# A change to a kernel

A Trainium2 kernel in Tile for eight cores. Each change is traced through the code before it is run; then its result is given, and at the end why.

## The inputs

From the reference program:

~~~python
kernel_name = 'mk_xattn_seq_d1_seqx_r2_d6ad87'
~~~

The reference program's inputs, by name, type and shape, before any split over the cores:

~~~text
x: bfloat16 [4, 2048, 640]
ctx_2048: bfloat16 [4, 77, 1024]
fside_S_0: bfloat16 [2048]
L0_xattn_W_q: bfloat16 [640, 640]
L0_xattn_W_k: bfloat16 [1024, 640]
L0_xattn_W_v: bfloat16 [1024, 640]
L0_xattn_W_k_ip: bfloat16 [1024, 640]
L0_xattn_W_v_ip: bfloat16 [1024, 640]
L0_xattn_W_out: bfloat16 [640, 640]
L0_xattn_b_out: bfloat16 [640]
~~~

## The kernel

This version passes the check below.

~~~python
from contextlib import ExitStack
import numpy as np
import concourse.bass as bass
from concourse import mybir
from concourse.kernels.custom_comms import collective as chip_collective
from concourse.libnrt import PhysicalAddress, get_dma_mask_from_physical, logical_to_physical_core_id
BF = mybir.dt.bfloat16
F32 = mybir.dt.float32
ALU = mybir.AluOpType
ACTF = mybir.ActivationFunctionType
AX = mybir.AxisListType
H, D, C, E, T, NIP = 20, 32, 640, 1024, 73, 4
CT = T + NIP
G = 5
EPS2 = 1e-24
LNS = 2.0 ** 18
SCALE = 32 ** -0.5
ROWS = 1024
GX = T + 5
CHUNKS = [(0, 384), (384, 384), (768, 256)]
NMAX = 384
Z_LO, Z_HI, Q_HI = 0.5, 2.0 ** 15, 2.0 ** 45
def input_shard_spec():
    ab = ("core_a", "core_b")
    return {
        "x": (ab, "hbm", None),
        "ctx_2048": (ab, None, None),
        "fside_S_0": ("hbm",),
    }
def kernel(tc, ins, outs):
    nc = tc.nc
    out = outs[0]
    x = ins["x"].rearrange("a s c -> (a s) c")
    ctx = ins["ctx_2048"].rearrange("a t e -> (a t) e")
    mask = ins["fside_S_0"]
    wq_d, wk_d, wv_d = ins["L0_xattn_W_q"], ins["L0_xattn_W_k"], ins["L0_xattn_W_v"]
    wki_d, wvi_d = ins["L0_xattn_W_k_ip"], ins["L0_xattn_W_v_ip"]
    wo_d, bo_d = ins["L0_xattn_W_out"], ins["L0_xattn_b_out"]
    NT = ROWS // 128
    of = out.rearrange("b s c -> (b s) c").rearrange("(r t p) c -> p r t c", r=8, p=128)
    with (
        tc.sbuf_pool(name="const", bufs=1) as cp,
        tc.sbuf_pool(name="work", bufs=2) as wp,
        tc.psum_pool(name="ps", bufs=2) as pp,
    ):
        early = ExitStack()
        ep = early.enter_context(tc.sbuf_pool(name="early", bufs=1, side="right"))
        nc.scalar.preload_act_table_set("natural_log_exp_and_others")
        xn = cp.tile([128, NT, C], BF, name="xn")
        xv = x.rearrange("(t p) c -> p t c", p=128)
        ctxn = cp.tile([CT, E], BF, name="ctxn")
        wq = cp.tile([128, 5, C], BF, name="wq")
        wk = ep.tile([128, 8, C], BF, name="wk")
        wki = ep.tile([128, 8, C], BF, name="wki")
        wv = ep.tile([128, 8, C], BF, name="wv")
        wvi = ep.tile([128, 8, C], BF, name="wvi")
        wo = cp.tile([128, 5, C], BF, name="wo")
        bb = cp.tile([128, C], BF, name="bb")
        mk = cp.tile([128, NT], BF, name="mk")
        def wview(w):
            return w.rearrange("(k p) c -> p k c", p=128)
        T0 = CHUNKS[0][1] // 128
        nc.sync.dma_start(out=xn[:, 0:T0], in_=xv[:, 0:T0])
        nc.sync.dma_start(out=ctxn[:], in_=ctx)
        nc.sync.dma_start(out=wq[:], in_=wview(wq_d))
        nc.sync.dma_start(out=wk[:], in_=wview(wk_d))
        nc.sync.dma_start(out=xn[:, T0:NT], in_=xv[:, T0:NT])
        nc.sync.dma_start(out=wki[:], in_=wview(wki_d))
        nc.sync.dma_start(out=wvi[:], in_=wview(wvi_d))
        nc.sync.dma_start(out=wv[:], in_=wview(wv_d))
        nc.sync.dma_start(out=wo[:], in_=wview(wo_d))
        nc.sync.dma_start(out=bb[:], in_=bo_d[:].unsqueeze(0).broadcast_to([128, C]))
        nc.sync.dma_start(out=mk[:], in_=mask[:].rearrange("(t p) -> p t", p=128), allow_slow_non_contiguous=True)
        def select(t, pattern, base, fill, op, mult=1):
            nc.gpsimd.affine_select(out=t, in_=t, pattern=pattern, compare_op=op, fill=fill, base=base, channel_multiplier=mult)
        ident = cp.tile([128, 128], BF, name="ident")
        nc.gpsimd.memset(ident[:], 0.0)
        select(ident[:], [[-1, 128]], 0, 1.0, ALU.not_equal)
        ones = cp.tile([128, T], BF, name="ones")
        nc.gpsimd.memset(ones[:], 1.0)
        pick = cp.tile([GX, 6], BF, name="pick")
        nc.gpsimd.memset(pick[:], 0.0)
        select(pick[:], [[-1, 6]], -72, 1.0, ALU.not_equal)
        nc.gpsimd.memset(pick[:, 0:1], 1.0)
        select(pick[:, 0:1], [[0, 1]], 72, 0.0, ALU.is_ge, mult=-1)
        eb = [cp.tile([128, H, NMAX], BF, name=f"eb{i}") for i in range(2)]
        two_ones = float(np.frombuffer(np.uint32(0x3F803F80).tobytes(), np.float32)[0])
        def ones_rows(e_):
            for g in range(G):
                nc.gpsimd.memset(e_[64:96, 4 * g : 4 * g + 4].bitcast(F32), two_ones)
        ones_rows(eb[0])
        hm = cp.tile([80, H, D], BF, name="hm")
        nc.gpsimd.memset(hm[:], 1.0)
        select(hm[:], [[-4, H], [0, D]], 0, 0.0, ALU.is_ge)
        select(hm[:], [[4, H], [0, D]], 3, 0.0, ALU.is_ge, mult=-1)
        ones_rows(eb[1])
        selrb = cp.tile([100, H, D], BF, name="selrb")
        nc.gpsimd.memset(selrb[:], 0.0)
        select(selrb[:], [[-1, H], [0, D]], -80, 1.0, ALU.not_equal)
        mkf = cp.tile([128, NT], F32, name="mkf")
        selm = cp.tile([128, G, T], BF, name="selm")
        nc.gpsimd.memset(selm[:], 0.0)
        for j in range(4):
            select(selm[:], [[-1, G], [0, T]], -32 * j, 1.0, ALU.not_equal)
        negm = cp.tile([128, 2, 4, 32], BF, name="negm")
        nc.gpsimd.memset(negm[:], 0.0)
        nhalf = cp.tile([128, 2 * H], F32, name="nhalf")
        nc.gpsimd.memset(nhalf[:], -0.5)
        zst = cp.tile([128, 3, len(CHUNKS)], F32, name="zst")
        safe = cp.tile([128, 4], F32, name="safe")
        safes = cp.tile([128, 8], F32, name="safes")
        onef = cp.tile([128, 1], F32, name="onef")
        nc.gpsimd.memset(onef[:], 1.0)
        bad = cp.tile([1, 1], mybir.dt.int32, name="bad")
        cT = cp.tile([128, 8, CT], BF, name="cT")
        cipr = cp.tile([128, 8, H, NIP], BF, name="cipr")
        cip2 = cp.tile([128, 8, NIP], BF, name="cip2")
        gx = cp.tile([T, GX], BF, name="gx")
        nip = cp.tile([T, NIP], F32, name="nip")
        kT = cp.tile([128, G, T], BF, name="kT")
        kib = cp.tile([128, G, 4, NIP], BF, name="kib")
        vsb = cp.tile([T, C], BF, name="vsb")
        vib = cp.tile([80, H, D], BF, name="vib")
        def mbank(dt=F32, n=512):
            return pp.tile([128, n], dt, name="mb", tag="m", bufs=3)
        def ctx_unit():
            pst = pp.tile([128, 8, 80], BF, name="pst", tag="m", bufs=3)
            for k in range(8):
                nc.tensor.transpose(pst[:, k, 0:CT], ctxn[:, 128 * k : 128 * k + 128], ident[0:CT, 0:CT])
            nc.vector.tensor_copy(out=cT[:], in_=pst[:, :, 0:CT])
            nc.vector.tensor_tensor(out=cip2[:], in0=cT[:, :, T:CT], in1=cT[:, :, T:CT], op=ALU.mult)
        def gram_unit():
            psg = mbank()
            for k in range(8):
                nc.tensor.matmul(psg[0:T, 0:CT], cT[:, k, 0:T], cT[:, k, :], start=(k == 0), stop=(k == 7))
            psn = mbank()
            for k in range(8):
                nc.tensor.matmul(psn[0:T, 0:NIP], ones[:, 0:T], cip2[:, k, :], start=(k == 0), stop=(k == 7))
            nc.vector.tensor_scalar(out=nip[:], in0=psn[0:T, 0:NIP], scalar1=EPS2, scalar2=None, op0=ALU.max)
            nc.scalar.activation(out=nip[:], in_=nip[:], func=ACTF.Ln, scale=LNS)
            nc.scalar.activation(out=nip[:], in_=nip[:], func=ACTF.Exp, scale=-0.5)
            nc.vector.tensor_copy(out=gx[:, 0:T], in_=psg[0:T, 0:T])
            nc.vector.scalar_tensor_tensor(out=gx[:, T:CT], in0=psg[0:T, T:CT], scalar=0.5 * LNS, in1=nip[:], op0=ALU.mult, op1=ALU.mult)
            nc.vector.memset(gx[:, CT:GX], 1.0)
        def k_unit(g):
            ps = mbank()
            for k in range(8):
                nc.tensor.matmul(ps[:, 0:T], wk[:, k, 128 * g : 128 * g + 128], cT[:, k, 0:T], start=(k == 0), stop=(k == 7))
            nc.vector.tensor_scalar(out=kT[:, g], in0=ps[:, 0:T], scalar1=SCALE, scalar2=None, op0=ALU.mult)
        def ki_unit():
            nc.vector.tensor_copy(out=cipr[:], in_=cT[:, :, T:CT].unsqueeze(2).to_broadcast([128, 8, H, NIP]))
            nc.vector.memset(kib[:], 0.0)
            ps = mbank()
            for g in range(G):
                for k in range(8):
                    nc.tensor.matmul(ps[:, 4 * g : 4 * g + 4], wki[:, k, 128 * g : 128 * g + 128], cT[:, k, T:CT], start=(k == 0), stop=(k == 7))
            psv = ps[:, 0 : 4 * G].rearrange("p (g n) -> p g n", n=NIP)
            for j in range(4):
                nc.vector.tensor_scalar(out=kib[32 * j : 32 * j + 32, :, j, :], in0=psv[32 * j : 32 * j + 32], scalar1=SCALE, scalar2=None, op0=ALU.mult)
        def vi_unit(hf):
            ps2 = mbank()
            for k in range(8):
                nc.tensor.matmul(ps2[0:80, 0:320], cipr[:, k].rearrange("p h n -> p (h n)"), wvi[:, k, 320 * hf : 320 * hf + 320], start=(k == 0), stop=(k == 7))
            nc.vector.tensor_tensor(
                out=vib[:, 10 * hf : 10 * hf + 10],
                in0=ps2[0:80, 0:320].rearrange("p (h d) -> p h d", d=D),
                in1=hm[:, 10 * hf : 10 * hf + 10],
                op=ALU.mult,
            )
        def v_unit(hf):
            ps2 = mbank()
            for k in range(8):
                nc.tensor.matmul(ps2[0:T, 0:320], cT[:, k, 0:T], wv[:, k, 320 * hf : 320 * hf + 320], start=(k == 0), stop=(k == 7))
            nc.scalar.copy(out=vsb[:, 320 * hf : 320 * hf + 320], in_=ps2[0:T, 0:320])
        def flag_unit():
            nc.vector.tensor_reduce(out=safe[:, 0:1], in_=zst[:, 0], axis=AX.X, op=ALU.min)
            nc.vector.tensor_reduce(out=safe[:, 1:2], in_=zst[:, 1], axis=AX.X, op=ALU.max)
            nc.vector.tensor_reduce(out=safe[:, 2:3], in_=zst[:, 2], axis=AX.X, op=ALU.max)
            nc.vector.tensor_scalar(out=safe[:, 0:1], in0=safe[:, 0:1], scalar1=Z_LO, scalar2=None, op0=ALU.is_ge)
            nc.vector.scalar_tensor_tensor(out=safe[:, 0:1], in0=safe[:, 1:2], scalar=Z_HI, in1=safe[:, 0:1], op0=ALU.is_le, op1=ALU.mult)
            nc.vector.scalar_tensor_tensor(out=safe[:, 3:4], in0=safe[:, 2:3], scalar=Q_HI, in1=safe[:, 0:1], op0=ALU.is_le, op1=ALU.mult)
        def flag_send():
            cc = late_s["cc"]
            cc.remote_dma_broadcast_einops(safes[:], safe[:, 3:4], remote_sem=cc.sems[NT], repeat="R p f -> S p (R f)")
        def flag_recv():
            cc = late_s["cc"]
            cc.wait_inc(cc.sems[NT], 16, acquire=[safes[:]])
            ps = mbank()
            nc.tensor.matmul(ps[0:1, 0:8], onef[:], safes[:], start=True, stop=True)
            tot = wp.tile([1, 1], F32, name="tot", bufs=1)
            nc.vector.tensor_reduce(out=tot[:], in_=ps[0:1, 0:8], axis=AX.X, op=ALU.add)
            nc.vector.tensor_scalar(out=bad[:], in0=tot[:], scalar1=1024.0, scalar2=None, op0=ALU.not_equal)
        NCH = len(CHUNKS)
        S = [dict() for _ in range(NCH)]
        def x_unit(ci, c):
            t0, n = CHUNKS[ci]
            if c == 0:
                S[ci]["xT"] = wp.tile([128, 5, NMAX], BF, name="xT", bufs=1)
                S[ci]["qT"] = wp.tile([128, 5, NMAX], BF, name="qT")
            xT = S[ci]["xT"]
            ps = mbank(BF)
            for t in range(n // 128):
                nc.tensor.transpose(ps[:, 128 * t : 128 * t + 128], xn[:, t0 // 128 + t, 128 * c : 128 * c + 128], ident[:])
            if ci == 0 and c % 2:
                nc.vector.tensor_copy(out=xT[:, c, 0:n], in_=ps[:, 0:n])
            else:
                nc.scalar.copy(out=xT[:, c, 0:n], in_=ps[:, 0:n])
        def q_unit(ci, g):
            t0, n = CHUNKS[ci]
            ps = mbank()
            for k in range(5):
                nc.tensor.matmul(ps[:, 0:n], wq[:, k, 128 * g : 128 * g + 128], S[ci]["xT"][:, k, 0:n], start=(k == 0), stop=(k == 4))
            nc.scalar.copy(out=S[ci]["qT"][:, g, 0:n], in_=ps[:, 0:n])
        def e_score(ci, p):
            t0, n = CHUNKS[ci]
            g, j0 = p // 2, 2 * (p % 2)
            ps = pp.tile([128, 2, 512], F32, name="pss", tag="s", bufs=1)
            for a in range(2):
                r = slice(32 * (j0 + a), 32 * (j0 + a) + 32)
                nc.tensor.matmul(ps[0:T, a, 0:n], kT[r, g], S[ci]["qT"][r, g, 0:n], start=True, stop=True)
            h = 4 * g + j0
            nc.scalar.activation(out=eb[ci % 2][0:T, h : h + 2, 0:n], in_=ps[0:T, :, 0:n], func=ACTF.Exp)
        def e_gram(ci, p):
            t0, n = CHUNKS[ci]
            e = eb[ci % 2]
            ws = []
            for a in range(2):
                h = 2 * p + a
                pg = pp.tile([128, 512], F32, name="pge", tag="ge", bufs=2)
                nc.tensor.matmul(pg[0:GX, 0:n], gx[:], e[0:T, h, 0:n], start=True, stop=True)
                w = wp.tile([GX, NMAX], BF, name="w", bufs=4)
                nc.vector.tensor_tensor(out=w[:, 0:n], in0=pg[0:GX, 0:n], in1=e[0:GX, h, 0:n], op=ALU.mult)
                ws.append(w)
            S[ci]["w", p] = ws
        def e_pick(ci, p):
            t0, n = CHUNKS[ci]
            tt = n // 128
            if p == 0:
                S[ci]["pw"] = pp.tile([128, 512], F32, name="pw", tag="wo", bufs=1)
            pwv = S[ci]["pw"][:, 0 : tt * 120].rearrange("p (t h s) -> p t h s", t=tt, h=H)
            for a, w in enumerate(S[ci].pop(("w", p))):
                for t in range(tt):
                    nc.tensor.matmul(pwv[:, t, 2 * p + a], w[:, 128 * t : 128 * t + 128], pick[:], start=True, stop=True)
        def ip_units(ci):
            t0, n = CHUNKS[ci]
            tt = n // 128
            tt0 = t0 // 128
            th = tt * H
            d = {}
            bc = [128, th, NIP]
            def u1():
                d["ws"] = ws = wp.tile([128, 4 * H, 6], F32, name="ws")
                nc.scalar.copy(out=ws[:, 0:th], in_=S[ci]["pw"][:, 0 : th * 6].rearrange("p (m s) -> p m s", s=6))
                nc.vector.tensor_reduce(out=zst[:, 0, ci : ci + 1], in_=ws[:, 0:th, 5], axis=AX.X, op=ALU.min)
                nc.vector.tensor_reduce(out=zst[:, 1, ci : ci + 1], in_=ws[:, 0:th, 5], axis=AX.X, op=ALU.max)
                nc.vector.tensor_reduce(out=zst[:, 2, ci : ci + 1], in_=ws[:, 0:th, 0], axis=AX.X, op=ALU.max)
                d["q"], d["ec"], d["z"] = ws[:, 0:th, 0], ws[:, 0:th, 1:5], ws[:, 0:th, 5]
                d["psi"] = psi = mbank()
                for t in range(tt):
                    for g in range(G):
                        nc.tensor.matmul(
                            psi[:, 80 * t + 16 * g : 80 * t + 16 * g + 16],
                            S[ci]["qT"][:, g, 128 * t : 128 * t + 128],
                            kib[:, g].rearrange("p j n -> p (j n)"),
                            start=True, stop=True,
                        )
                d["pa"] = wp.tile([128, 4, 128], BF, name="pa")
                z2 = wp.tile([128, 4 * H], F32, name="z2")
                zm = wp.tile([128, 4 * H], F32, name="zm")
                d["z2"], d["zm"] = z2[:, 0:th], zm[:, 0:th]
                nc.gpsimd.tensor_tensor(out=d["z2"], in0=d["z"], in1=d["z"], op=ALU.mult)
                nc.gpsimd.tensor_tensor(
                    out=d["zm"].rearrange("p (t h) -> p t h", h=H),
                    in0=d["z"].rearrange("p (t h) -> p t h", h=H),
                    in1=mkf[:, tt0 : tt0 + tt].unsqueeze(2).to_broadcast([128, tt, H]), op=ALU.mult)
            def u2():
                rz = wp.tile([128, 4 * H], F32, name="rz")
                nc.vector.scalar_tensor_tensor(out=d["z2"], in0=d["z2"], scalar=EPS2, in1=d["q"], op0=ALU.mult, op1=ALU.max)
                nc.scalar.activation(out=d["z2"], in_=d["z2"], func=ACTF.Ln, scale=LNS)
                nc.scalar.activation(out=d["z2"], in_=d["z2"], func=ACTF.Exp, scale=-0.5)
                nc.vector.reciprocal(out=rz[:, 0:th], in_=d["z"])
                nc.gpsimd.tensor_copy(out=d["pa"][:, 0:tt, 80:100], in_=rz[:, 0:th].rearrange("p (t h) -> p t h", h=H))
            def u3():
                rs = wp.tile([128, 4 * H], F32, name="rs")
                fu = wp.tile([128, 4 * H, NIP], F32, name="fu")
                d["rs"], fv = rs[:, 0:th], fu[:, 0:th]
                d["fv"] = fv
                nc.vector.tensor_tensor(out=fv, in0=d["ec"], in1=d["z2"].unsqueeze(2).to_broadcast(bc), op=ALU.mult)
                nc.vector.tensor_tensor(out=fv, in0=d["psi"][:, 0 : th * NIP].rearrange("p (m n) -> p m n", n=NIP), in1=fv, op=ALU.add)
                nc.vector.tensor_reduce(out=d["rs"], in_=fv, axis=AX.X, op=ALU.max)
                nc.vector.tensor_tensor(out=fv, in0=fv, in1=d["rs"].unsqueeze(2).to_broadcast(bc), op=ALU.subtract)
                nc.scalar.activation(out=fv, in_=fv, func=ACTF.Exp)
            def u4():
                fv, rs = d["fv"], d["rs"]
                nc.vector.tensor_reduce(out=rs, in_=fv, axis=AX.X, op=ALU.add)
                nc.vector.reciprocal(out=rs, in_=rs)
                nc.vector.tensor_tensor(out=rs, in0=rs, in1=d["zm"], op=ALU.mult)
                nc.vector.tensor_tensor(
                    out=d["pa"][:, 0:tt, 0:80].rearrange("p t (h n) -> p t h n", n=NIP),
                    in0=fv.rearrange("p (t h) n -> p t h n", h=H),
                    in1=rs.rearrange("p (t h) -> p t h", h=H).unsqueeze(3).to_broadcast([128, tt, H, NIP]),
                    op=ALU.mult)
            def u5():
                pt_ = mbank(BF)
                for t in range(tt):
                    nc.tensor.transpose(pt_[0:100, 128 * t : 128 * t + 128], d["pa"][:, t, 0:100], ident[:])
                pt = wp.tile([100, NMAX], BF, name="pt")
                nc.scalar.copy(out=pt[:, 0:n], in_=pt_[0:100, 0:n])
                S[ci]["pt"] = pt
            return [u1, u2, u3, u4, u5]
        def a_unit(ci, g):
            t0, n = CHUNKS[ci]
            if g == 0:
                S[ci]["aT"] = wp.tile([128, G, NMAX], BF, name="aT")
            pt, e, aT = S[ci]["pt"], eb[ci % 2], S[ci]["aT"]
            pr = mbank()
            nc.tensor.matmul(pr[:, 0:n], selrb[:, 4 * g : 4 * g + 4].rearrange("p h d -> p (h d)"), pt[:, 0:n], start=True, stop=True)
            pv = mbank()
            nc.tensor.matmul(pv[:, 0:n], vib[:, 4 * g : 4 * g + 4].rearrange("p h d -> p (h d)"), pt[0:80, 0:n], start=True, stop=False, skip_group_check=True)
            for j in range(4):
                h = 4 * g + j
                nc.tensor.matmul(pv[32 * j : 32 * j + 32, 0:n], vsb[:, 32 * h : 32 * h + 32], e[0:T, h, 0:n], start=False, stop=(j == 3), skip_group_check=True)
            rb = wp.tile([128, NMAX], BF, name="rb")
            nc.scalar.copy(out=rb[:, 0:n], in_=pr[:, 0:n])
            nc.vector.tensor_tensor(out=aT[:, g, 0:n], in0=pv[:, 0:n], in1=rb[:, 0:n], op=ALU.mult)
        obs = {}
        def o_unit(ci, t, hf):
            t0, n = CHUNKS[ci]
            ti = t0 // 128 + t
            if hf == 0:
                ob = wp.tile([128, C], BF, name="ob", bufs=4)
                xb = wp.tile([128, C], F32, name="xb", bufs=2)
                nc.gpsimd.tensor_tensor(out=xb[:], in0=xn[:, ti], in1=bb[:], op=ALU.add)
                obs[ti] = ob, xb
            ob, xb = obs[ti]
            ps = mbank()
            cs = slice(320 * hf, 320 * hf + 320)
            aT = S[ci]["aT"]
            for k in range(5):
                nc.tensor.matmul(ps[:, 0:320], aT[:, k, 128 * t : 128 * t + 128], wo[:, k, cs], start=(k == 0), stop=(k == 4))
            nc.vector.tensor_tensor(out=ob[:, cs], in0=ps[:, 0:320], in1=xb[:, cs], op=ALU.add)
            if hf == 1:
                send(ti, ob)
        late_s = {}
        def send(ti, ob):
            everys, cc = late_s["everys"], late_s["cc"]
            ev = everys[ti]
            for arm in tc.SwitchCoreId([mybir.EngineType.Pool, mybir.EngineType.SP], n=256):
                me = arm.logical % 8
                root = arm.logical - me
                dst = logical_to_physical_core_id(root, arm.node_id_4, trn_type="TRN2")
                if me == 0:
                    if ti == 0:
                        cc.wait_entry_barrier(synchronizes=[everys[0][:]])
                    inc = 0
                    for r in range(1, 8):
                        p2 = logical_to_physical_core_id(root + r, arm.node_id_4, trn_type="TRN2")
                        inc += bin(get_dma_mask_from_physical(p2, dst)).count("1")
                    nc.sync.dma_start(out=of[:, 0, ti, :], in_=ob[:])
                    cc.wait_inc(cc.sems[ti], inc, acquire=[ev[:]])
                    nc.sync.dma_start(out=of[:, 1:8, ti, :], in_=ev[:])
                else:
                    pa_ = PhysicalAddress.from_phys(dst, node_id=arm.node_id_4)
                    cc.remote_dma(
                        ev[:, me - 1, :], ob[:], remote_sem=cc.sems[ti], pid=pa_.pnc, routing_id=pa_.rid,
                        dma_engine_mask=get_dma_mask_from_physical(arm.pa.phys, dst),
                    )
        NS = 256
        def exact_chunk(c0, mine):
            t0, tt = c0, NS // 128
            th = tt * H
            e = eb[0]
            xT = wp.tile([128, 5, NMAX], BF, name="xT", bufs=1)
            qT = wp.tile([128, 5, NMAX], BF, name="qT")
            for c in range(5):
                ps = mbank(BF)
                for t in range(tt):
                    nc.tensor.transpose(ps[:, 128 * t : 128 * t + 128], xn[:, t0 // 128 + t, 128 * c : 128 * c + 128], ident[:])
                nc.scalar.copy(out=xT[:, c, 0:NS], in_=ps[:, 0:NS])
            for g in range(G):
                ps = mbank()
                for k in range(5):
                    nc.tensor.matmul(ps[:, 0:NS], wq[:, k, 128 * g : 128 * g + 128], xT[:, k, 0:NS], start=(k == 0), stop=(k == 4))
                nc.scalar.copy(out=qT[:, g, 0:NS], in_=ps[:, 0:NS])
            for t in range(tt):
                for j in range(4):
                    ps = mbank()
                    for g in range(G):
                        nc.tensor.matmul(
                            ps[:, T * g : T * g + T], qT[32 * j : 32 * j + 32, g, 128 * t : 128 * t + 128], kT[32 * j : 32 * j + 32, g],
                            start=True, stop=True)
                    nc.vector.tensor_reduce(
                        out=negm[:, t, j, 0:G], in_=ps[:, 0 : G * T].rearrange("p (g t) -> p g t", t=T),
                        axis=AX.X, op=ALU.max, negate=True)
            ps = mbank(BF)
            for t in range(tt):
                nc.tensor.transpose(ps[:, 128 * t : 128 * t + 128], negm[:, t].rearrange("p j s -> p (j s)"), ident[:])
            mT = wp.tile([128, NS], BF, name="mT", bufs=1)
            nc.vector.tensor_copy(out=mT[:], in_=ps[:, 0:NS])
            pw = pp.tile([128, 512], F32, name="pw", tag="wo", bufs=1)
            pwv = pw[:, 0 : tt * 120].rearrange("p (t h s) -> p t h s", t=tt, h=H)
            for h in range(H):
                g, r = h // 4, slice(32 * (h % 4), 32 * (h % 4) + 32)
                ps = mbank()
                nc.tensor.matmul(ps[0:T, 0:NS], kT[r, g], qT[r, g, 0:NS], start=True, stop=False)
                nc.tensor.matmul(ps[0:T, 0:NS], selm[r, g], mT[r, 0:NS], start=False, stop=True)
                nc.scalar.activation(out=e[0:T, h, 0:NS], in_=ps[0:T, 0:NS], func=ACTF.Exp)
                pg = pp.tile([128, 512], F32, name="pge", tag="ge", bufs=2)
                nc.tensor.matmul(pg[0:GX, 0:NS], gx[:], e[0:T, h, 0:NS], start=True, stop=True)
                w = wp.tile([GX, NMAX], BF, name="w", bufs=4)
                nc.vector.tensor_tensor(out=w[:, 0:NS], in0=pg[0:GX, 0:NS], in1=e[0:GX, h, 0:NS], op=ALU.mult)
                for t in range(tt):
                    nc.tensor.matmul(pwv[:, t, h], w[:, 128 * t : 128 * t + 128], pick[:], start=True, stop=True)
            ws = wp.tile([128, 4 * H, 6], F32, name="ws")
            nc.scalar.copy(out=ws[:, 0:th], in_=pw[:, 0 : th * 6].rearrange("p (m s) -> p m s", s=6))
            q_, ec, z = ws[:, 0:th, 0], ws[:, 0:th, 1:5], ws[:, 0:th, 5]
            psi = mbank()
            for t in range(tt):
                for g in range(G):
                    nc.tensor.matmul(
                        psi[:, 80 * t + 16 * g : 80 * t + 16 * g + 16], qT[:, g, 128 * t : 128 * t + 128],
                        kib[:, g].rearrange("p j n -> p (j n)"), start=True, stop=True)
            pa = wp.tile([128, 4, 128], BF, name="pa")
            z2 = wp.tile([128, 4 * H], F32, name="z2")[:, 0:th]
            zm = wp.tile([128, 4 * H], F32, name="zm")[:, 0:th]
            rs = wp.tile([128, 4 * H], F32, name="rs")[:, 0:th]
            fv = wp.tile([128, 4 * H, NIP], F32, name="fu")[:, 0:th]
            bc = [128, th, NIP]
            nc.vector.tensor_tensor(out=z2, in0=z, in1=z, op=ALU.mult)
            nc.vector.scalar_tensor_tensor(out=z2, in0=z2, scalar=EPS2, in1=q_, op0=ALU.mult, op1=ALU.max)
            nc.gpsimd.tensor_tensor(out=z2, in0=z2, in1=nhalf[:, 0:th], op=ALU.pow)
            nc.vector.tensor_scalar(out=z2, in0=z2, scalar1=LNS ** -0.5, scalar2=None, op0=ALU.mult)
            nc.vector.tensor_tensor(
                out=zm.rearrange("p (t h) -> p t h", h=H), in0=z.rearrange("p (t h) -> p t h", h=H),
                in1=mkf[:, t0 // 128 : t0 // 128 + tt].unsqueeze(2).to_broadcast([128, tt, H]), op=ALU.mult)
            nc.vector.reciprocal(out=rs, in_=z)
            nc.vector.tensor_copy(out=pa[:, 0:tt, 80:100], in_=rs.rearrange("p (t h) -> p t h", h=H))
            nc.vector.tensor_tensor(out=fv, in0=ec, in1=z2.unsqueeze(2).to_broadcast(bc), op=ALU.mult)
            nc.vector.tensor_tensor(out=fv, in0=psi[:, 0 : th * NIP].rearrange("p (m n) -> p m n", n=NIP), in1=fv, op=ALU.add)
            nc.vector.tensor_reduce(out=rs, in_=fv, axis=AX.X, op=ALU.max)
            nc.vector.tensor_tensor(out=fv, in0=fv, in1=rs.unsqueeze(2).to_broadcast(bc), op=ALU.subtract)
            nc.scalar.activation(out=fv, in_=fv, func=ACTF.Exp)
            nc.vector.tensor_reduce(out=rs, in_=fv, axis=AX.X, op=ALU.add)
            nc.vector.reciprocal(out=rs, in_=rs)
            nc.vector.tensor_tensor(out=rs, in0=rs, in1=zm, op=ALU.mult)
            nc.vector.tensor_tensor(
                out=pa[:, 0:tt, 0:80].rearrange("p t (h n) -> p t h n", n=NIP), in0=fv.rearrange("p (t h) n -> p t h n", h=H),
                in1=rs.rearrange("p (t h) -> p t h", h=H).unsqueeze(3).to_broadcast([128, tt, H, NIP]), op=ALU.mult)
            pt_ = mbank(BF)
            for t in range(tt):
                nc.tensor.transpose(pt_[0:100, 128 * t : 128 * t + 128], pa[:, t, 0:100], ident[:])
            pt = wp.tile([100, NMAX], BF, name="pt")
            nc.scalar.copy(out=pt[:, 0:NS], in_=pt_[0:100, 0:NS])
            aT = wp.tile([128, G, NMAX], BF, name="aT")
            for g in range(G):
                pr = mbank()
                nc.tensor.matmul(pr[:, 0:NS], selrb[:, 4 * g : 4 * g + 4].rearrange("p h d -> p (h d)"), pt[:, 0:NS], start=True, stop=True)
                pv = mbank()
                nc.tensor.matmul(pv[:, 0:NS], vib[:, 4 * g : 4 * g + 4].rearrange("p h d -> p (h d)"), pt[0:80, 0:NS], start=True, stop=False, skip_group_check=True)
                for j in range(4):
                    h = 4 * g + j
                    nc.tensor.matmul(pv[32 * j : 32 * j + 32, 0:NS], vsb[:, 32 * h : 32 * h + 32], e[0:T, h, 0:NS], start=False, stop=(j == 3), skip_group_check=True)
                rb = wp.tile([128, NMAX], BF, name="rb")
                nc.scalar.copy(out=rb[:, 0:NS], in_=pr[:, 0:NS])
                nc.vector.tensor_tensor(out=aT[:, g, 0:NS], in0=pv[:, 0:NS], in1=rb[:, 0:NS], op=ALU.mult)
            for t in range(tt):
                ti = t0 // 128 + t
                ob = wp.tile([128, C], BF, name="ob", bufs=4)
                xb = wp.tile([128, C], F32, name="xb", bufs=2)
                nc.vector.tensor_tensor(out=xb[:], in0=xn[:, ti], in1=bb[:], op=ALU.add)
                for hf in range(2):
                    ps = mbank()
                    cs = slice(320 * hf, 320 * hf + 320)
                    for k in range(5):
                        nc.tensor.matmul(ps[:, 0:320], aT[:, k, 128 * t : 128 * t + 128], wo[:, k, cs], start=(k == 0), stop=(k == 4))
                    nc.vector.tensor_tensor(out=ob[:, cs], in0=ps[:, 0:320], in1=xb[:, cs], op=ALU.add)
                nc.sync.dma_start(out=mine[128 * ti : 128 * ti + 128], in_=ob[:])
        mine_d = nc.dram_tensor("mine_d", [ROWS, C], BF)
        all_d = nc.dram_tensor("all_d", [8 * ROWS, C], BF)
        def exact():
            for c0 in range(0, ROWS, NS):
                exact_chunk(c0, mine_d)
            chip_collective(tc, "AllGather", ALU.bypass, [list(range(8))], [mine_d[:]], [all_d[:]])
            nc.sync.dma_start(out=out.rearrange("b s c -> (b s) c"), in_=all_d[:])
        def P(f, *a):
            return lambda: f(*a)
        ET = mybir.EngineType
        with ExitStack() as late, tc.manual_schedule(engines={ET.PE, ET.Activation, ET.DVE}):
            for c in range(5):
                x_unit(0, c)
            ctx_unit()
            gram_unit()
            for g in range(G):
                q_unit(0, g)
            for g in range(G):
                k_unit(g)
            nc.gpsimd.tensor_copy(out=mkf[:], in_=mk[:])
            def go_late():
                early.close()
                lp = late.enter_context(tc.sbuf_pool(name="late", bufs=1, side="right"))
                late_s["everys"] = everys = [lp.tile([128, 7, C], BF, name=f"every{t}") for t in range(NT)]
                late_s["cc"] = late.enter_context(
                    tc.collective(replica_groups=[list(range(8))], shared_outs=[ev[:] for ev in everys] + [safes[:]], sems=NT + 1))
            slots = [(ci, p) for ci in range(NCH) for p in range(10)]
            fill = {ci: [] for ci in range(NCH)}
            for ci in range(NCH):
                n = CHUNKS[ci][1]
                fl = fill[ci]
                ip = ip_units(ci - 1) if ci else []
                nxt = []
                if ci + 1 < NCH:
                    nxt = [P(x_unit, ci + 1, c) for c in range(5)] + [P(q_unit, ci + 1, g) for g in range(G)]
                if ci == 0:
                    fl += nxt[0:5] + [ki_unit] + nxt[5:] + [P(vi_unit, 0), P(vi_unit, 1), P(v_unit, 0), P(v_unit, 1), go_late]
                else:
                    late_units = [P(a_unit, ci - 1, g) for g in range(G)]
                    late_units += [P(o_unit, ci - 1, t, hf) for t in range(CHUNKS[ci - 1][1] // 128) for hf in range(2)]
                    k = 0
                    for u in ip:
                        fl.append(u)
                        fl += nxt[k : k + 2]
                        k += 2
                    fl += nxt[k:] + late_units
            SKEW = 2
            for s in range(len(slots) + 2):
                if s < len(slots):
                    ci, p = slots[s]
                    e_score(ci, p)
                    fl = fill[ci]
                    if p >= 2 or ci == 0:
                        k = -(-len(fl) // (10 - p))
                    else:
                        k = 0
                else:
                    k = 0
                for _ in range(k // 2):
                    fl.pop(0)()
                if 1 <= s <= len(slots):
                    e_gram(*slots[s - 1])
                for _ in range(k - k // 2):
                    fl.pop(0)()
                if s >= 2:
                    e_pick(*slots[s - 2])
            last = NCH - 1
            for u in ip_units(last):
                u()
            flag_unit()
            flag_send()
            for g in range(G):
                a_unit(last, g)
            for t in range(CHUNKS[last][1] // 128):
                for hf in range(2):
                    o_unit(last, t, hf)
            flag_recv()
        rv = nc.values_load(bad[:], min_val=0, max_val=1)
        with tc.If(rv > 0):
            exact()
~~~

## The check

Each version is built for the chip and then run in the instruction-level simulator with its race detector on. The run must end, and the outputs must be finite and agree with the reference within bounds. A version can fail by a data race, a semaphore race, a deadlock, NaN or inf, wrong values, a read of memory that it has not written, or a refusal by the build. The simulator fills memory that was never written with NaN and refuses most reads of bytes that still belong to an earlier tile. Tile gives a tile its slot at its first write; tiles of one tag take their slots in the order in which the code first writes them, while other ready work may be reordered; a deadlock over slots is found when the kernel is built.

## Change 1, to the kernel above

~~~diff
--- before.py
+++ after.py
@@ -56,21 +56,26 @@
         wvi = ep.tile([128, 8, C], BF, name="wvi")
         wo = cp.tile([128, 5, C], BF, name="wo")
         bb = cp.tile([128, C], BF, name="bb")
-        mk = cp.tile([128, NT], BF, name="mk")
+        mk = cp.tile([NT, 128], BF, name="mk")
         def wview(w):
             return w.rearrange("(k p) c -> p k c", p=128)
         T0 = CHUNKS[0][1] // 128
+        T1 = T0 + CHUNKS[1][1] // 128
         nc.sync.dma_start(out=xn[:, 0:T0], in_=xv[:, 0:T0])
         nc.sync.dma_start(out=ctxn[:], in_=ctx)
         nc.sync.dma_start(out=wq[:], in_=wview(wq_d))
-        nc.sync.dma_start(out=wk[:], in_=wview(wk_d))
-        nc.sync.dma_start(out=xn[:, T0:NT], in_=xv[:, T0:NT])
+        nc.sync.dma_start(out=wk[:, 0:4], in_=wview(wk_d)[:, 0:4])
+        nc.sync.dma_start(out=wk[:, 4:8], in_=wview(wk_d)[:, 4:8])
+        nc.sync.dma_start(out=xn[:, T0:T1], in_=xv[:, T0:T1])
+        nc.sync.dma_start(out=mk[:], in_=mask[:].rearrange("(t p) -> t p", p=128))
         nc.sync.dma_start(out=wki[:], in_=wview(wki_d))
+        nc.sync.dma_start(out=wv[:], in_=wview(wv_d))
         nc.sync.dma_start(out=wvi[:], in_=wview(wvi_d))
-        nc.sync.dma_start(out=wv[:], in_=wview(wv_d))
+        nc.sync.dma_start(out=xn[:, T1:NT], in_=xv[:, T1:NT])
         nc.sync.dma_start(out=wo[:], in_=wview(wo_d))
         nc.sync.dma_start(out=bb[:], in_=bo_d[:].unsqueeze(0).broadcast_to([128, C]))
-        nc.sync.dma_start(out=mk[:], in_=mask[:].rearrange("(t p) -> p t", p=128), allow_slow_non_contiguous=True)
+        wu = cp.tile([128, 512], BF, name="wu")
+        nc.vector.memset(wu[:], 0.0)
         def select(t, pattern, base, fill, op, mult=1):
             nc.gpsimd.affine_select(out=t, in_=t, pattern=pattern, compare_op=op, fill=fill, base=base, channel_multiplier=mult)
         ident = cp.tile([128, 128], BF, name="ident")
@@ -142,11 +147,16 @@
             nc.vector.tensor_copy(out=gx[:, 0:T], in_=psg[0:T, 0:T])
             nc.vector.scalar_tensor_tensor(out=gx[:, T:CT], in0=psg[0:T, T:CT], scalar=0.5 * LNS, in1=nip[:], op0=ALU.mult, op1=ALU.mult)
             nc.vector.memset(gx[:, CT:GX], 1.0)
-        def k_unit(g):
+        def k_unit():
             ps = mbank()
             for k in range(8):
-                nc.tensor.matmul(ps[:, 0:T], wk[:, k, 128 * g : 128 * g + 128], cT[:, k, 0:T], start=(k == 0), stop=(k == 7))
-            nc.vector.tensor_scalar(out=kT[:, g], in0=ps[:, 0:T], scalar1=SCALE, scalar2=None, op0=ALU.mult)
+                for g in range(G):
+                    nc.tensor.matmul(ps[:, T * g : T * g + T], wk[:, k, 128 * g : 128 * g + 128], cT[:, k, 0:T], start=(k == 0 and g == 0), stop=(k == 7), skip_group_check=True)
+            nc.vector.tensor_scalar(out=kT[:].rearrange("p g t -> p (g t)"), in0=ps[:, 0 : G * T], scalar1=SCALE, scalar2=None, op0=ALU.mult)
+        def mask_unit():
+            ps = mbank(BF)
+            nc.tensor.transpose(ps[:, 0:NT], mk[:], ident[0:NT, 0:NT])
+            nc.vector.tensor_copy(out=mkf[:], in_=ps[:, 0:NT])
         def ki_unit():
             nc.vector.tensor_copy(out=cipr[:], in_=cT[:, :, T:CT].unsqueeze(2).to_broadcast([128, 8, H, NIP]))
             nc.vector.memset(kib[:], 0.0)
@@ -211,36 +221,34 @@
             for k in range(5):
                 nc.tensor.matmul(ps[:, 0:n], wq[:, k, 128 * g : 128 * g + 128], S[ci]["xT"][:, k, 0:n], start=(k == 0), stop=(k == 4))
             nc.scalar.copy(out=S[ci]["qT"][:, g, 0:n], in_=ps[:, 0:n])
-        def e_score(ci, p):
-            t0, n = CHUNKS[ci]
-            g, j0 = p // 2, 2 * (p % 2)
-            ps = pp.tile([128, 2, 512], F32, name="pss", tag="s", bufs=1)
-            for a in range(2):
-                r = slice(32 * (j0 + a), 32 * (j0 + a) + 32)
-                nc.tensor.matmul(ps[0:T, a, 0:n], kT[r, g], S[ci]["qT"][r, g, 0:n], start=True, stop=True)
-            h = 4 * g + j0
-            nc.scalar.activation(out=eb[ci % 2][0:T, h : h + 2, 0:n], in_=ps[0:T, :, 0:n], func=ACTF.Exp)
-        def e_gram(ci, p):
+        def e_score(ci, g):
+            t0, n = CHUNKS[ci]
+            tiles = [pp.tile([128, 512], F32, name="pss", tag="sg", bufs=4) for _ in range(4)]
+            for j in range(4):
+                r = slice(32 * j, 32 * j + 32)
+                nc.tensor.matmul(tiles[j][0:T, 0:n], kT[r, g], S[ci]["qT"][r, g, 0:n], start=True, stop=True)
+            for j in range(4):
+                nc.scalar.activation(out=eb[ci % 2][0:T, 4 * g + j, 0:n], in_=tiles[j][0:T, 0:n], func=ACTF.Exp)
+        def e_gram(ci, g):
             t0, n = CHUNKS[ci]
             e = eb[ci % 2]
-            ws = []
-            for a in range(2):
-                h = 2 * p + a
-                pg = pp.tile([128, 512], F32, name="pge", tag="ge", bufs=2)
+            w = wp.tile([GX, 4, NMAX], BF, name="w", bufs=2)
+            S[ci]["w", g] = w
+            for j in range(4):
+                h = 4 * g + j
+                pg = pp.tile([128, 512], F32, name="pge", tag="sg", bufs=4)
                 nc.tensor.matmul(pg[0:GX, 0:n], gx[:], e[0:T, h, 0:n], start=True, stop=True)
-                w = wp.tile([GX, NMAX], BF, name="w", bufs=4)
-                nc.vector.tensor_tensor(out=w[:, 0:n], in0=pg[0:GX, 0:n], in1=e[0:GX, h, 0:n], op=ALU.mult)
-                ws.append(w)
-            S[ci]["w", p] = ws
-        def e_pick(ci, p):
+                nc.vector.tensor_tensor(out=w[:, j, 0:n], in0=pg[0:GX, 0:n], in1=e[0:GX, h, 0:n], op=ALU.mult)
+        def e_pick(ci, g):
             t0, n = CHUNKS[ci]
             tt = n // 128
-            if p == 0:
+            if g == 0:
                 S[ci]["pw"] = pp.tile([128, 512], F32, name="pw", tag="wo", bufs=1)
             pwv = S[ci]["pw"][:, 0 : tt * 120].rearrange("p (t h s) -> p t h s", t=tt, h=H)
-            for a, w in enumerate(S[ci].pop(("w", p))):
+            w = S[ci].pop(("w", g))
+            for j in range(4):
                 for t in range(tt):
-                    nc.tensor.matmul(pwv[:, t, 2 * p + a], w[:, 128 * t : 128 * t + 128], pick[:], start=True, stop=True)
+                    nc.tensor.matmul(pwv[:, t, 4 * g + j], w[:, j, 128 * t : 128 * t + 128], pick[:], start=True, stop=True)
         def ip_units(ci):
             t0, n = CHUNKS[ci]
             tt = n // 128
@@ -251,9 +259,6 @@
             def u1():
                 d["ws"] = ws = wp.tile([128, 4 * H, 6], F32, name="ws")
                 nc.scalar.copy(out=ws[:, 0:th], in_=S[ci]["pw"][:, 0 : th * 6].rearrange("p (m s) -> p m s", s=6))
-                nc.vector.tensor_reduce(out=zst[:, 0, ci : ci + 1], in_=ws[:, 0:th, 5], axis=AX.X, op=ALU.min)
-                nc.vector.tensor_reduce(out=zst[:, 1, ci : ci + 1], in_=ws[:, 0:th, 5], axis=AX.X, op=ALU.max)
-                nc.vector.tensor_reduce(out=zst[:, 2, ci : ci + 1], in_=ws[:, 0:th, 0], axis=AX.X, op=ALU.max)
                 d["q"], d["ec"], d["z"] = ws[:, 0:th, 0], ws[:, 0:th, 1:5], ws[:, 0:th, 5]
                 d["psi"] = psi = mbank()
                 for t in range(tt):
@@ -264,37 +269,37 @@
                             kib[:, g].rearrange("p j n -> p (j n)"),
                             start=True, stop=True,
                         )
+                d["fi"] = wp.tile([128, 4 * H, NIP], F32, name="fi")[:, 0:th]
                 d["pa"] = wp.tile([128, 4, 128], BF, name="pa")
-                z2 = wp.tile([128, 4 * H], F32, name="z2")
-                zm = wp.tile([128, 4 * H], F32, name="zm")
-                d["z2"], d["zm"] = z2[:, 0:th], zm[:, 0:th]
-                nc.gpsimd.tensor_tensor(out=d["z2"], in0=d["z"], in1=d["z"], op=ALU.mult)
-                nc.gpsimd.tensor_tensor(
-                    out=d["zm"].rearrange("p (t h) -> p t h", h=H),
-                    in0=d["z"].rearrange("p (t h) -> p t h", h=H),
-                    in1=mkf[:, tt0 : tt0 + tt].unsqueeze(2).to_broadcast([128, tt, H]), op=ALU.mult)
             def u2():
-                rz = wp.tile([128, 4 * H], F32, name="rz")
-                nc.vector.scalar_tensor_tensor(out=d["z2"], in0=d["z2"], scalar=EPS2, in1=d["q"], op0=ALU.mult, op1=ALU.max)
+                d["z2"] = wp.tile([128, 4 * H], F32, name="z2")[:, 0:th]
+                nc.vector.scalar_tensor_tensor(out=d["z2"], in0=d["z"], scalar=EPS2, in1=d["z"], op0=ALU.mult, op1=ALU.mult)
+                nc.vector.tensor_tensor(out=d["z2"], in0=d["z2"], in1=d["q"], op=ALU.max)
+                nc.scalar.copy(out=d["fi"], in_=d["psi"][:, 0 : th * NIP].rearrange("p (m n) -> p m n", n=NIP))
                 nc.scalar.activation(out=d["z2"], in_=d["z2"], func=ACTF.Ln, scale=LNS)
                 nc.scalar.activation(out=d["z2"], in_=d["z2"], func=ACTF.Exp, scale=-0.5)
-                nc.vector.reciprocal(out=rz[:, 0:th], in_=d["z"])
-                nc.gpsimd.tensor_copy(out=d["pa"][:, 0:tt, 80:100], in_=rz[:, 0:th].rearrange("p (t h) -> p t h", h=H))
             def u3():
-                rs = wp.tile([128, 4 * H], F32, name="rs")
-                fu = wp.tile([128, 4 * H, NIP], F32, name="fu")
-                d["rs"], fv = rs[:, 0:th], fu[:, 0:th]
+                fv = wp.tile([128, 4 * H, NIP], F32, name="fu")[:, 0:th]
+                d["rs"] = wp.tile([128, 4 * H], F32, name="rs")[:, 0:th]
                 d["fv"] = fv
                 nc.vector.tensor_tensor(out=fv, in0=d["ec"], in1=d["z2"].unsqueeze(2).to_broadcast(bc), op=ALU.mult)
-                nc.vector.tensor_tensor(out=fv, in0=d["psi"][:, 0 : th * NIP].rearrange("p (m n) -> p m n", n=NIP), in1=fv, op=ALU.add)
+                nc.vector.tensor_tensor(out=fv, in0=d["fi"], in1=fv, op=ALU.add)
                 nc.vector.tensor_reduce(out=d["rs"], in_=fv, axis=AX.X, op=ALU.max)
                 nc.vector.tensor_tensor(out=fv, in0=fv, in1=d["rs"].unsqueeze(2).to_broadcast(bc), op=ALU.subtract)
                 nc.scalar.activation(out=fv, in_=fv, func=ACTF.Exp)
             def u4():
                 fv, rs = d["fv"], d["rs"]
+                rz = wp.tile([128, 4 * H], F32, name="rz")[:, 0:th]
+                zm = wp.tile([128, 4 * H], F32, name="zm")[:, 0:th]
+                nc.vector.tensor_tensor(
+                    out=zm.rearrange("p (t h) -> p t h", h=H),
+                    in0=d["z"].rearrange("p (t h) -> p t h", h=H),
+                    in1=mkf[:, tt0 : tt0 + tt].unsqueeze(2).to_broadcast([128, tt, H]), op=ALU.mult)
+                nc.vector.reciprocal(out=rz, in_=d["z"])
+                nc.vector.tensor_copy(out=d["pa"][:, 0:tt, 80:100], in_=rz.rearrange("p (t h) -> p t h", h=H))
                 nc.vector.tensor_reduce(out=rs, in_=fv, axis=AX.X, op=ALU.add)
                 nc.vector.reciprocal(out=rs, in_=rs)
-                nc.vector.tensor_tensor(out=rs, in0=rs, in1=d["zm"], op=ALU.mult)
+                nc.vector.tensor_tensor(out=rs, in0=rs, in1=zm, op=ALU.mult)
                 nc.vector.tensor_tensor(
                     out=d["pa"][:, 0:tt, 0:80].rearrange("p t (h n) -> p t h n", n=NIP),
                     in0=fv.rearrange("p (t h) n -> p t h n", h=H),
@@ -307,6 +312,10 @@
                 pt = wp.tile([100, NMAX], BF, name="pt")
                 nc.scalar.copy(out=pt[:, 0:n], in_=pt_[0:100, 0:n])
                 S[ci]["pt"] = pt
+                ws = d["ws"]
+                nc.vector.tensor_reduce(out=zst[:, 0, ci : ci + 1], in_=ws[:, 0:th, 5], axis=AX.X, op=ALU.min)
+                nc.vector.tensor_reduce(out=zst[:, 1, ci : ci + 1], in_=ws[:, 0:th, 5], axis=AX.X, op=ALU.max)
+                nc.vector.tensor_reduce(out=zst[:, 2, ci : ci + 1], in_=ws[:, 0:th, 0], axis=AX.X, op=ALU.max)
             return [u1, u2, u3, u4, u5]
         def a_unit(ci, g):
             t0, n = CHUNKS[ci]
@@ -405,9 +414,9 @@
                 nc.tensor.matmul(ps[0:T, 0:NS], kT[r, g], qT[r, g, 0:NS], start=True, stop=False)
                 nc.tensor.matmul(ps[0:T, 0:NS], selm[r, g], mT[r, 0:NS], start=False, stop=True)
                 nc.scalar.activation(out=e[0:T, h, 0:NS], in_=ps[0:T, 0:NS], func=ACTF.Exp)
-                pg = pp.tile([128, 512], F32, name="pge", tag="ge", bufs=2)
+                pg = pp.tile([128, 512], F32, name="pge", tag="sg", bufs=4)
                 nc.tensor.matmul(pg[0:GX, 0:NS], gx[:], e[0:T, h, 0:NS], start=True, stop=True)
-                w = wp.tile([GX, NMAX], BF, name="w", bufs=4)
+                w = wp.tile([GX, 4, NMAX], BF, name="w", bufs=2)[:, 0]
                 nc.vector.tensor_tensor(out=w[:, 0:NS], in0=pg[0:GX, 0:NS], in1=e[0:GX, h, 0:NS], op=ALU.mult)
                 for t in range(tt):
                     nc.tensor.matmul(pwv[:, t, h], w[:, 128 * t : 128 * t + 128], pick[:], start=True, stop=True)
@@ -482,68 +491,80 @@
                 exact_chunk(c0, mine_d)
             chip_collective(tc, "AllGather", ALU.bypass, [list(range(8))], [mine_d[:]], [all_d[:]])
             nc.sync.dma_start(out=out.rearrange("b s c -> (b s) c"), in_=all_d[:])
-        def P(f, *a):
-            return lambda: f(*a)
+        def P(cost, f, *a):
+            return cost, lambda: f(*a)
+        CYC = 1 / 1950.0
+        def x_fill(ci):
+            return [P(CHUNKS[ci][1] * CYC, x_unit, ci, c) for c in range(5)]
+        def q_fill(ci):
+            return [P(5 * CHUNKS[ci][1] * CYC, q_unit, ci, g) for g in range(G)]
+        def a_fill(ci):
+            return [P(3 * CHUNKS[ci][1] * CYC + 0.25, a_unit, ci, g) for g in range(G)]
+        def o_fill(ci):
+            return [P(5 * 320 * CYC, o_unit, ci, t, hf) for t in range(CHUNKS[ci][1] // 128) for hf in range(2)]
+        def weave(chain, work, gap):
+            res, work = [], list(work)
+            for u in chain:
+                res.append(P(0.1, u))
+                acc = 0.0
+                while work and acc < gap:
+                    acc += work[0][0]
+                    res.append(work.pop(0))
+            return res + work
         ET = mybir.EngineType
         with ExitStack() as late, tc.manual_schedule(engines={ET.PE, ET.Activation, ET.DVE}):
+            pwu = mbank()
+            for _ in range(7):
+                nc.tensor.matmul(pwu[:], wu[:, 0:128], wu[:], start=True, stop=True)
             for c in range(5):
                 x_unit(0, c)
             ctx_unit()
             gram_unit()
             for g in range(G):
                 q_unit(0, g)
-            for g in range(G):
-                k_unit(g)
-            nc.gpsimd.tensor_copy(out=mkf[:], in_=mk[:])
+            k_unit()
             def go_late():
                 early.close()
                 lp = late.enter_context(tc.sbuf_pool(name="late", bufs=1, side="right"))
                 late_s["everys"] = everys = [lp.tile([128, 7, C], BF, name=f"every{t}") for t in range(NT)]
                 late_s["cc"] = late.enter_context(
                     tc.collective(replica_groups=[list(range(8))], shared_outs=[ev[:] for ev in everys] + [safes[:]], sems=NT + 1))
-            slots = [(ci, p) for ci in range(NCH) for p in range(10)]
-            fill = {ci: [] for ci in range(NCH)}
+            HOLD = 3
+            fills = []
             for ci in range(NCH):
-                n = CHUNKS[ci][1]
-                fl = fill[ci]
-                ip = ip_units(ci - 1) if ci else []
-                nxt = []
-                if ci + 1 < NCH:
-                    nxt = [P(x_unit, ci + 1, c) for c in range(5)] + [P(q_unit, ci + 1, g) for g in range(G)]
+                nxt = x_fill(ci + 1) + q_fill(ci + 1) if ci + 1 < NCH else []
                 if ci == 0:
-                    fl += nxt[0:5] + [ki_unit] + nxt[5:] + [P(vi_unit, 0), P(vi_unit, 1), P(v_unit, 0), P(v_unit, 1), go_late]
+                    fl = nxt + [P(0.1, mask_unit), P(1.3, ki_unit)]
+                    fl += [P(1.3, v_unit, 0), P(1.3, v_unit, 1), P(1.3, vi_unit, 0), P(1.3, vi_unit, 1), P(0, go_late)]
                 else:
-                    late_units = [P(a_unit, ci - 1, g) for g in range(G)]
-                    late_units += [P(o_unit, ci - 1, t, hf) for t in range(CHUNKS[ci - 1][1] // 128) for hf in range(2)]
-                    k = 0
-                    for u in ip:
-                        fl.append(u)
-                        fl += nxt[k : k + 2]
-                        k += 2
-                    fl += nxt[k:] + late_units
-            SKEW = 2
-            for s in range(len(slots) + 2):
-                if s < len(slots):
-                    ci, p = slots[s]
-                    e_score(ci, p)
-                    fl = fill[ci]
-                    if p >= 2 or ci == 0:
-                        k = -(-len(fl) // (10 - p))
-                    else:
-                        k = 0
-                else:
-                    k = 0
-                for _ in range(k // 2):
-                    fl.pop(0)()
-                if 1 <= s <= len(slots):
-                    e_gram(*slots[s - 1])
-                for _ in range(k - k // 2):
-                    fl.pop(0)()
-                if s >= 2:
-                    e_pick(*slots[s - 2])
+                    fl = weave(ip_units(ci - 1), nxt, 0.9) + a_fill(ci - 1) + o_fill(ci - 1)
+                fills.append(fl)
+            held = fills[-1][-HOLD:]
+            del fills[-1][-HOLD:]
+            prev = None
+            for ci in range(NCH):
+                fl = fills[ci]
+                total = sum(c for c, _ in fl)
+                done = 0.0
+                def run(upto):
+                    nonlocal done
+                    while fl and done + fl[0][0] / 2 <= upto:
+                        c, f = fl.pop(0)
+                        f()
+                        done += c
+                for g in range(G):
+                    e_score(ci, g)
+                    if prev:
+                        e_pick(*prev)
+                    prev = ci, g
+                    run(total * (2 * g + 1) / 10)
+                    e_gram(ci, g)
+                    run(total * (2 * g + 2) / 10)
+                run(1e9)
+            e_pick(*prev)
             last = NCH - 1
-            for u in ip_units(last):
-                u()
+            for _, f in weave(ip_units(last), held, 0.5):
+                f()
             flag_unit()
             flag_send()
             for g in range(G):
~~~

### Trace

1. The hunks in order.
- Loads: `mk` becomes `[NT, 128]`, `wk` loads in two halves, `xn` in three parts, `wv` moves ahead, and `wu` (1,024 B) is zeroed on VectorE.
- `k_unit` makes all five groups in one `m` bank. `mask_unit` transposes `mk` into `mkf`.
- `e_score`, `e_gram` and `e_pick` work on four heads. Tags `s` and `ge` become `sg` with 4 bufs, and `w` becomes `[GX, 4, NMAX]` with 2 bufs.
- `ip_units`: `fi` is new, the Pool work moves to DVE, and the `zst` reductions move to `u5`.
- `exact_chunk` takes the new `sg` and `w` shapes.
- The scheduler uses cost-weighted fills, `weave`, `HOLD` and a seven-matmul warm-up.

2. Loads. T0 = 3 and T1 = 3 + 3 = 6, so `xn` parts 0:3, 3:6 and 6:8 cover all eight blocks. Chunk 1 reads blocks 3..5 and chunk 2 reads 6..7. `wk[:, 0:4]` and `wk[:, 4:8]` cover k = 0..7. Every byte read has a writer.

3. Mask. `mask[:].rearrange("(t p) -> t p", p=128)` gives mk[t,p] = mask[128t+p]. The transpose takes 8 partitions × 128 and `ident[0:NT, 0:NT]`, and yields [128, 8] in a BF bank. The output dtype equals the input dtype. Eight 2-byte elements are an even run starting at a word boundary, so the pairing caveat in the Trainium skill's PSUM page does no damage. `tensor_copy` then writes all of `mkf`. Its readers are `u4`, first run in chunk 1, and `exact`; `mask_unit` is in `fills[0]`, which is drained by `run(1e9)` before chunk 1.

4. Does `k_unit` lose partial sums? Five groups are open at once in one bank, columns 73g..73g+72, in all 365 fp32 = 1,460 B, within 2 KiB. Only k=0, g=0 has `start`. That matmul writes 128 partitions, so it clears the written-bits of the whole bank in all four quadrants. At k=0, g=1 columns 73..145 have clear bits and are overwritten; at k=1, g=0 the bits are set and it adds; k=7, g=4 adds to columns 292..364. The PSUM page names this very idiom, one `first_mm` with disjoint columns. Stale data of an earlier tile is never added. The flat `kT` view is 365 contiguous elements with g outer, matching `T * g`. The question closes in favour of the code.

5. Warm-up. `pwu` is [128,512] fp32, one whole bank. Seven `start=True` matmuls overwrite it with zeros from `wu`, which `nc.vector.memset(wu[:], 0.0)` writes. Nobody reads `pwu`; its last accessor is PE, so its slot frees on PE progress alone.

6. PSUM count: `m` 3, `sg` 4, `wo` 1, total 8 banks. Exactly full, no overflow. In `e_score` the four row tiles (partitions 32j) each write a separate `tiles[j]`, hence separate banks, so the row-tile collision rule is respected.

7. Can `sg` deadlock? For g=0, PE fills four `pss`; ScalarE runs four Exps in order; each frees one slot. `pge` j=0 needs the gram of head 0, whose Exp also freed a slot. VectorE's multiply frees each `pge`. Score of g=1 waits for those multiplies, which precede it in program order. Every wait points backwards, in the middle trip (chunk 1, g=2) and the last (chunk 2, g=4) too.

8. `w` and `pw`. Trip order: score(0,0), gram(0,0), score(0,1), pick(0,0), gram(0,1), so at most two `w` live. `w[:, j, 128*t...]` matches the writer's `w[:, j, 0:n]`. `pw` has one slot: pick(0,4) runs after score(1,0), then `u1` of chunk 0 must run before pick(1,0) takes the slot, and `run(total/10)` runs it. The chunk-1 total is about 0.66+3.28+0.5+4.2+4.9 = 13.5, so the limit is 1.35, and `u1` needs 0.05. For chunk 2 the total is 0.5+4.2+2.5 = 7.2, limit 0.72; all five u's run there (the fifth needs 0.45), after pick(1,4). Closed by `fl[0][0] / 2 <= upto`.

9. `psi` in tag `m`. In chunk 1, after `u1`, the weave adds five x units (0.131 each, 0.656) and one q unit before reaching 0.9. Six `m` tiles pass while `psi` is held until `u2` copies it to `fi`. They need a single slot each, and two others remain. Slots come from whichever are free; the earlier version likewise sent at least four `m` tiles past a held `psi` with three slots. Their evacuations precede `u2` on ScalarE, and none needs `psi`'s slot. In the tail only one held o unit lies between `u1` and `u2`. `a_unit` needs two slots and comes after `u5`, when `psi` is free.

10. Other reused tiles. `qT` of chunk 2 takes chunk 0's slot: its last reader is `u1` of chunk 0, first in the weave and before q_fill(2). `xT` (one buffer) for chunk 1 follows q_unit(0); for chunk 2 it follows the drained `fills[0]`. `eb[0]` is rewritten by chunk 2 only after a_unit(0) in `fills[1]`. Rows 73..77 of `eb` keep their ones, since Exp writes `0:T`. `aT` of chunk 2 needs o_fill(0), already drained.

11. Held units: o(1,1,1), o(1,2,0), o(1,2,1). `obs[4]` was made by o(1,1,0) in the main part. `weave` places them after `u1`, `u2`, `u3` of chunk 2, and each reads `S[1]["aT"]`, still live. `send` order stays 4, 5, then 6, 7.

12. `ip_units` arithmetic. `(z*EPS2)*z`, then max with `q`, equals the old form up to rounding; with z near 1 the product is about 1e-24, a normal fp32. `fi` is copied before `u3` reads it. `pa` columns 0:80 and 80:100 are both written in `u4`, ahead of the transpose of 0:100. `ws` stays live until `u5`, and no third `ws` is written before that. All three `u5` calls precede `flag_unit`, so `zst` is fully written. The new DVE operands are SBUF fp32 starting at partition 0, except the PSUM reads, which have one PSUM input each.

13. `go_late` is last in `fills[0]`, after ki, v and vi, so the early weights are finished; the first `send` comes in chunk 1. `vi_unit` follows `ki_unit`, which writes `cipr`.

14. SBUF growth: `w` +3,072, `fi` +2,560, `wu` +1,024, `mk` +240, about 6.9 KB. Const is near 69 KB, work near 53 KB, late 71,680 B: about 194 KB against roughly 213 KB usable (208 KiB). More than 5 KiB is free.

15. Exact branch. `wp.tile([GX, 4, NMAX])[:, 0]` is [GX, NMAX] with the tag's shape; the `sg` bufs agree. `mkf` is ready.

16. Weighing. No certain fault was found. The riskiest new access is the interleaved accumulation in `k_unit`, closed by `start=(k == 0 and g == 0)`; next is the longer hold on `psi`, closed by the two other `m` slots. The forecast is a pass, with some doubt left for slot assignment in tag `m`.

Verdict before the run: it passes the check (chance of passing: 86 in 100).

### Result

The version passed the check.

## Why change 1 passed

A near version was refused by the build:

~~~text
AssertionError: In a pool, same tags must have the same bufs, align_bytes and offset, but bufs 4 != 2 or align_bytes 32 != 32 or offset None != None for w
~~~

From that version to this one:

~~~diff
--- before.py
+++ after.py
@@ -417,5 +417,5 @@
                 pg = pp.tile([128, 512], F32, name="pge", tag="sg", bufs=4)
                 nc.tensor.matmul(pg[0:GX, 0:NS], gx[:], e[0:T, h, 0:NS], start=True, stop=True)
-                w = wp.tile([GX, NMAX], BF, name="w", bufs=4)
+                w = wp.tile([GX, 4, NMAX], BF, name="w", bufs=2)[:, 0]
                 nc.vector.tensor_tensor(out=w[:, 0:NS], in0=pg[0:GX, 0:NS], in1=e[0:GX, h, 0:NS], op=ALU.mult)
                 for t in range(tt):
~~~

The easiest place to break was `exact_chunk`, which the main-path edits could have left behind. There `w` is a default tag, in the same pool `wp` as the `w` of `e_gram`. `e_gram` now asks for `[GX, 4, NMAX]` with `bufs=2`.

The near version still had `w = wp.tile([GX, NMAX], BF, name="w", bufs=4)` in `exact_chunk`. The message reports `bufs 4 != 2` for `w`, with alignment and offset equal. The rule comes from the message: in one pool, tiles of one tag must declare the same bufs. That the code sits under `tc.If(rv > 0)` did not help, since the build traces it anyway.

The passing line `w = wp.tile([GX, 4, NMAX], BF, name="w", bufs=2)[:, 0]` agrees on bufs and takes one [GX, NMAX] slice. Each head's `w` is read by its `pick` matmuls before the loop goes on, so two slots suffice. The `pge` tile there was also moved to `tag="sg", bufs=4`.

In `k_unit` the only `start` is at k=0, g=0, and the groups use disjoint columns. The PSUM page allows exactly that.

On a chip. No chip run of this version is shown, and a pass in the simulator leaves that open.

The trace in hindsight. The forecast was right. Steps 4, 6, 7 and 8 close the numerical and PSUM risks. Step 15 touches the deciding line but checks only its shape and "the `sg` bufs agree"; it leaves the bufs of `w`, 2 against 2, uncompared.

Step 12 is false in "The new DVE operands are SBUF fp32": the copy into `d["pa"][:, 0:tt, 80:100]` writes BF, and `wu` is BF too. Nothing follows from it.

Step 9 rested on a guess about how freed `m` slots are handed out; the pass settles that no deadlock arises there. The totals in steps 8 and 14 recount correctly.

To carry over. When a change alters the bufs of a tag in one function, compare every other `tile()` call with that tag or name in the same pool, including calls in a rarely taken branch, which the build traces as well.
